# A change to a kernel

A Trainium2 kernel in raw Bass. Each change is traced through the code before it is run; then its result is given, and at the end why.

## The inputs

From the reference program:

~~~python
kernel_name = 'mk_prb_d1_jaxref_r4_c44b06'
~~~

The reference program's inputs, by name, type and shape:

~~~text
L0_attn_x: float32 [2, 2048, 256]
L0_attn_W_Q: float32 [16, 64, 256]
L0_attn_b_Q: float32 [16, 64]
L0_attn_W_K: float32 [16, 64, 256]
L0_attn_b_K: float32 [16, 64]
L0_attn_W_V: float32 [16, 64, 256]
L0_attn_b_V: float32 [16, 64]
L0_attn_W_O: float32 [16, 256, 64]
L0_attn_b_O: float32 [256]
L0_ffn_router_weight: float32 [32, 256]
L0_ffn_e_score_correction_bias: float32 [32]
L0_ffn_gate_up_proj: float32 [32, 256, 256]
L0_ffn_down_proj: float32 [32, 256, 128]
L0_ffn_shared_gate: float32 [512, 256]
L0_ffn_shared_up: float32 [512, 256]
L0_ffn_shared_down: float32 [256, 512]
~~~

## The kernel

This version passes the check below. Parts that the changes do not touch are left out, as marked.

~~~python
from contextlib import ExitStack
import concourse.bass as bass
from concourse import mybir
F32 = mybir.dt.float32
F32R = mybir.dt.float32r
BF16 = mybir.dt.bfloat16
U32 = mybir.dt.uint32
ALU = mybir.AluOpType
ACT = mybir.ActivationFunctionType
AX = mybir.AxisListType
P = 128
B, T, D = 2, 2048, 256
TOK = B * T
NT = TOK // P
DK = D // P
H, DH = 16, 64
E, K = 32, 8
I, SI = 128, 512
CAP = 512
LIMIT, SCALE, EPS = 7.0, 2.5, 1e-5
CH = 512
NC = TOK // CH
TPC = CH // P
NS = T // P
SLOTS = E * CAP
def wait_pos(eng, sem, value):
    if not isinstance(value, int) or value > 0:
        eng.wait_ge(sem, value)
def wait_apart(eng, sem, value, passed):
    if isinstance(value, int):
        wait_pos(eng, sem, value)
    else:
        eng.wait_ge(sem, value)
        eng.sem_inc(passed, 1)
class Memory:
    def __init__(self, nc, stack, tag):
        self.nc, self.stack, self.tag = nc, stack, tag
    def sb(self, name, shape, dt=F32):
        return self.stack.enter_context(self.nc.sbuf_tensor(f"{self.tag}_{name}", shape, dt))
    def ps(self, name, shape, dt=F32):
        return self.stack.enter_context(self.nc.psum_tensor(f"{self.tag}_{name}", shape, dt))
    def sem(self, name):
        return self.stack.enter_context(self.nc.semaphore(f"{self.tag}_{name}"))
    def sems(self, name, n):
        return [self.sem(f"{name}{i}") for i in range(n)]
def project_and_route(nc, io, scr, keep, ahead):
    with ExitStack() as stack:
        m = Memory(nc, stack, "pr")
        ps = m.ps("ps", [P, 8, CH])
        x_sb = m.sb("x", [P, NT, D])
        xn = m.sb("xn", [P, NT, D])
        xnT = m.sb("xnT", [P, DK, TOK])
        wq = m.sb("wq", [P, DK, H * DH])
        wk = m.sb("wk", [P, DK, H * DH])
        wv = m.sb("wv", [P, DK, H * DH])
        wg = m.sb("wg", [P, DK, SI])
        wu = m.sb("wu", [P, DK, SI])
        wd = m.sb("wd", [P, SI // P, D])
        wr = m.sb("wr", [P, DK, E])
        bq = m.sb("bq", [P, H // 2])
        bk = m.sb("bk", [P, H // 2])
        bv = m.sb("bv", [P, H * DH])
        bo = m.sb("bo", [P, D])
        eb = m.sb("eb", [P, E])
        stats = m.sb("stats", [P, NT, 6])
        moments = m.sb("moments", [P, NT, 2])
        veps = m.sb("veps", [P, NT])
        minus_half = m.sb("minus_half", [P, NT])
        rstd = m.sb("rstd", [P, NT])
        score = m.sb("score", [P, NT, E])
        mask = m.sb("mask", [P, NT, E])
        weight = m.sb("weight", [P, NT, E])
        key = m.sb("key", [P, NT, E])
        ebase = m.sb("ebase", [P, NT, E])
        tables = m.sb("tables", [P, 2, NT, E])
        ta, tb = tables[:, 0, :, :], tables[:, 1, :, :]
        maskb = m.sb("maskb", [P, NT * E], BF16)
        top = m.sb("top", [P, NT, K])
        wsum = m.sb("wsum", [P, NT])
        earlier = m.sb("earlier", [P, P], BF16)
        onesb = m.sb("onesb", [P, P], BF16)
        stage_i = m.sb("stage_i", [P, 2, K], U32)
        part_hi = m.sb("part_hi", [P, 4, CH], F32R)
        part_lo = m.sb("part_lo", [P, 4, CH], F32R)
        v_sum = m.sb("v_sum", [P, 2, 512])
        zeros = v_sum[:, :, :].rearrange("p u c -> p (u c)")
        v_parts = [part[:, 2 * i:2 * i + 2, :].rearrange("p u c -> p (u c)")
                   .rearrange("p (h a c) -> p h a c", a=2, c=DH) for part in (part_hi, part_lo) for i in range(2)]
        silu_g = score[:, :, :].rearrange("p t e -> p (t e)").rearrange("p (u c) -> p u c", c=CH)
        hid = tables[:, :, :, :].rearrange("p a t e -> p (a t e)").rearrange("p (u c) -> p u c", c=CH)
        stage_x = ebase[:, 0:2 * D // E, :].rearrange("p t e -> p (t e)").rearrange("p (q d) -> p q d", d=D)
        qk_sums = ahead["xe"][:, :, 0:CH // D, :].rearrange("p q t d -> p q (t d)")
        score_T = qk_sums[0:E, :, :]
        base = key[:, :, :].rearrange("p t e -> p (t e)").rearrange("p (t d) -> p t d", d=D)
        x_loaded = m.sems("x_loaded", 4)
        wr_loaded = m.sem("wr_loaded")
        weights_loaded = m.sem("weights_loaded")
        zero_made = m.sem("zero_made")
        zero_stored = m.sem("zero_stored")
        consts_made = m.sem("consts_made")
        stats_done = m.sem("stats_done")
        moments_done = m.sem("moments_done")
        pool_step = m.sem("pool_step")
        rstd_done = m.sem("rstd_done")
        xn_done = m.sem("xn_done")
        xt_ready = m.sem("xt_ready")
        xnT_done = m.sem("xnT_done")
        logits_done = m.sem("logits_done")
        sigmoid_done = m.sem("sigmoid_done")
        scores_turned = m.sem("scores_turned")
        score_done = m.sem("score_done")
        mask_done = m.sem("mask_done")
        counts_done = m.sem("counts_done")
        counts_read = m.sem("counts_read")
        index_done = m.sem("index_done")
        route_step = m.sem("route_step")
        staged = m.sem("staged")
        scattered = m.sems("scattered", 2)
        qk_ready = m.sem("qk_ready")
        qk_hi = m.sem("qk_hi")
        qk_lo = m.sem("qk_lo")
        qk_sum = m.sem("qk_sum")
        qk_stored = m.sems("qk_stored", 4)
        v_ready = m.sem("v_ready")
        v_summed = m.sem("v_summed")
        v_hi = m.sem("v_hi")
        v_lo = m.sem("v_lo")
        v_stored = m.sems("v_stored", 4)
        gu_ready = m.sem("gu_ready")
        silu_done = m.sem("silu_done")
        hid_done = m.sem("hid_done")
        down_ready = m.sem("down_ready")
        base_done = m.sem("base_done")
        base_stored = m.sem("base_stored")
        sp_waits, pool_waits = m.sem("sp_waits"), m.sem("pool_waits")
        block = stack.enter_context(nc.Block())
        XG = NT // 4
        ZR = SLOTS // P // 4
        N_WEIGHTS = 11
        ROUTED = 3
        ZEROS_FIRST = 10
        COUNTS_AT = 7
        def qk_units(c):
            for u in range(H):
                yield c * H + u, u, u % 2, u // 2
        @block.sync
        def _(sp):
            sp.dma_start(wr[:, :, :], io["wr"]).then_inc(wr_loaded, 16)
            for g in range(4):
                sp.dma_start(x_sb[:, g * XG:(g + 1) * XG, :],
                             io["x"][g * XG * P:(g + 1) * XG * P, :].rearrange("(t p) d -> p t d", p=P)
                             ).then_inc(x_loaded[g], 16)
            for dst, src in ((wq, io["wq"]), (wk, io["wk"]), (wv, io["wv"]), (wg, io["wg"]),
                             (wu, io["wu"]), (wd, io["wd"])):
                sp.dma_start(dst[:, :, :], src).then_inc(weights_loaded, 16)
            sp.dma_start(bq[:, :], io["bq"]).then_inc(weights_loaded, 16)
            sp.dma_start(bk[:, :], io["bk"]).then_inc(weights_loaded, 16)
            sp.dma_start(bv[:, :], io["bv"].partition_broadcast(P)).then_inc(weights_loaded, 16)
            sp.dma_start(bo[:, :], io["bo"].partition_broadcast(P)).then_inc(weights_loaded, 16)
            sp.dma_start(eb[:, :], io["eb"].partition_broadcast(P)).then_inc(weights_loaded, 16)
            sp.wait_ge(zero_made, 1)
            def zero_rows(g):
                sp.dma_start(scr["xbuf"].rearrange("(g p r) d -> g p (r d)", p=P, r=4)[g], zeros
                             ).then_inc(zero_stored, 16)
            for g in range(ZEROS_FIRST):
                zero_rows(g)
            sp.dma_start(scr["ye"][SLOTS:SLOTS + P, :], zeros[:, 0:D]).then_inc(zero_stored, 16)
            def store_qk(c):
                for n, u, is_key, pair in qk_units(c):
                    dst = scr["k" if is_key else "q"]
                    wait_apart(sp, qk_lo, n + 1, sp_waits)
                    for part, src in ((0, part_hi), (1, part_lo)):
                        sp.dma_start(dst[part, pair * P:(pair + 1) * P, bass.ds(c * CH, CH)],
                                     src[:, u % 4, :].bitcast(F32)).then_inc(qk_stored[u % 4], 16)
                    if isinstance(n, int) and n % 3 == 2:
                        zero_rows(ZEROS_FIRST + n // 3)
            for c in range(ROUTED):
                store_qk(c)
            for g in range(ZEROS_FIRST + ROUTED * H // 3, ZR):
                zero_rows(g)
            with sp.Fori(0, NC) as c:
                wait_apart(sp, base_done, c + 1, sp_waits)
                sp.dma_start(scr["base"][:, bass.ds(c * TPC, TPC), :], base[:, :, :]).then_inc(base_stored, 16)
            with sp.Fori(ROUTED, NC) as c:
                store_qk(c)
            for t in range(NT):
                for half in range(2):
                    n = 2 * t + half
                    wait_apart(sp, v_lo, n + 1, sp_waits)
                    sp.dma_start(scr["v"][half * 8:half * 8 + 8, :, t, :].rearrange("h p c -> p h c"),
                                 v_parts[n % 4].rearrange("p h a c -> p h (a c)").bitcast(F32)
                                 ).then_inc(v_stored[n % 4], 16)
            for q in range(2):
                sp.wait_ge(scattered[q], NT // 2 * K * 16)
            for e in range(2):
                load_expert(sp, io, scr, ahead, e, e)
            for n in range(4):
                sp.wait_ge(qk_stored[n], NC * H // 4 * 32)
            for n in range(4):
                sp.wait_ge(v_stored[n], 2 * NT // 4 * 16)
            sp.wait_ge(base_stored, NC * 16)
            sp.wait_ge(zero_stored, (ZR + 1) * 16)
        @block.gpsimd
        def _(pool):
            ident, n = keep["ident"], 0
            nc.gpsimd.memset(ident[:, :], 0.0)
            nc.gpsimd.memset(earlier[:, :], 1.0)
            nc.gpsimd.memset(onesb[:, :], 1.0)
            nc.gpsimd.memset(minus_half[:, :], -0.5).then_inc(pool_step, 1)
            pool.wait_ge(pool_step, 1)
            nc.gpsimd.affine_select(out=ident[:, :], in_=ident[:, :], compare_op=ALU.not_equal, fill=1.0,
                                    base=0, pattern=[[-1, P]], channel_multiplier=1)
            nc.gpsimd.affine_select(out=earlier[:, :], in_=earlier[:, :], compare_op=ALU.is_gt, fill=0.0,
                                    base=0, pattern=[[1, P]], channel_multiplier=-1)
            nc.gpsimd.iota(ebase[:, :, :], pattern=[[0, NT], [CAP, E]], base=1, channel_multiplier=0,
                           allow_small_or_imprecise_dtypes=True).then_inc(consts_made, 1)
            for g in range(4):
                tiles = slice(g * XG, (g + 1) * XG)
                wait_apart(pool, moments_done, g + 1, pool_waits)
                nc.gpsimd.tensor_scalar(veps[:, tiles], moments[:, tiles, 1], EPS, None, ALU.add
                                        ).then_inc(pool_step, 1)
                wait_apart(pool, pool_step, g + 2, pool_waits)
                nc.gpsimd.tensor_tensor(rstd[:, tiles], veps[:, tiles], minus_half[:, tiles], ALU.pow
                                        ).then_inc(rstd_done, 1)
            for c in range(ROUTED):
                for n, u, is_key, pair in qk_units(c):
                    pool.wait_ge(qk_sum, n + 1)
                    nc.gpsimd.tensor_tensor(part_lo[:, u % 4, :], qk_sums[:, u % 2, :],
                                            part_hi[:, u % 4, :].bitcast(F32), ALU.subtract).then_inc(qk_lo, 1)
            pool.wait_ge(index_done, 1)
            pool.wait_ge(zero_stored, (ZR + 1) * 16)
            def scatter(i):
                for q in range(2):
                    wait_apart(pool, scattered[q], i * (K * 16), pool_waits)
                    nc.gpsimd.tensor_copy(stage_i[:, q, :], keep["index"][:, bass.ds(2 * i + q, 1), :]
                                          .rearrange("p a k -> p (a k)"))
                    nc.gpsimd.tensor_copy(stage_x[:, q, :], xn[:, bass.ds(2 * i + q, 1), :]
                                          .rearrange("p a d -> p (a d)")).then_inc(staged, 1)
                    wait_apart(pool, staged, 2 * i + q + 1, pool_waits)
                    for k in range(K):
                        nc.gpsimd.indirect_dma_start(
                            out=scr["xbuf"][:, :],
                            out_offset=bass.IndirectOffsetOnAxis(ap=stage_i[:, q, k:k + 1], axis=0),
                            in_=stage_x[:, q, :], in_offset=None,
                            bounds_check=SLOTS - 1, oob_is_err=False).then_inc(scattered[q], 16)
            scatter(0)
            with pool.Fori(1, NT // 2) as i:
                scatter(i)
            for q in range(2):
                pool.wait_ge(scattered[q], NT // 2 * K * 16)
        @block.scalar
        def _(act):
            def sigmoid(c):
                act.wait_ge(logits_done, c + 1)
                wait_pos(act, scores_turned, c - 1)
                nc.scalar.activation(score_T[:, c % 2, :], ps[0:E, 6 + c % 2, :], ACT.Sigmoid
                                     ).then_inc(sigmoid_done, 1)
            for c in range(NC):
                for n in (2 * c, 2 * c + 1):
                    act.wait_ge(xt_ready, n + 1)
                    nc.scalar.copy(xnT[:, n % 2, c * CH:(c + 1) * CH], ps[:, n % 4, :]).then_inc(xnT_done, 1)
                if c:
                    sigmoid(c - 1)
            sigmoid(NC - 1)
            for half in range(2):
                act.wait_ge(scores_turned, (half + 1) * NC // 2)
                nc.scalar.copy(score[:, half * 16:half * 16 + 16, :],
                               ps[:, 4 + half, :].rearrange("p (t e) -> p t e", e=E)).then_inc(score_done, 1)
            def qk_high(c):
                for n, u, is_key, pair in qk_units(c):
                    bias = (bk if is_key else bq)[:, pair:pair + 1]
                    act.wait_ge(qk_ready, n + 1)
                    wait_pos(act, qk_stored[u % 4], (c * 4 + u // 4) * 32)
                    nc.scalar.activation(part_hi[:, u % 4, :], ps[:, 4 + u % 4, :], ACT.Identity, bias=bias
                                         ).then_inc(qk_hi, 1)
                    if isinstance(c, int):
                        wait_pos(act, qk_lo, n - 1)
                        nc.scalar.activation(qk_sums[:, u % 2, :], ps[:, 4 + u % 4, :], ACT.Identity, bias=bias
                                             ).then_inc(qk_sum, 1)
            for c in range(ROUTED):
                qk_high(c)
            with act.Fori(0, NC) as c:
                for u in range(4):
                    act.wait_ge(gu_ready, c * 4 + u + 1)
                    nc.scalar.activation(silu_g[:, u % 2, :], ps[:, 2 * (u % 2), :], ACT.Silu
                                         ).then_inc(silu_done, 1)
            with act.Fori(ROUTED, NC) as c:
                qk_high(c)
            for u in range(4):
                act.wait_ge(qk_stored[u], NC * H // 4 * 32)
            for n in range(2 * NT):
                act.wait_ge(v_summed, n + 1)
                wait_pos(act, v_stored[n % 4], (n // 4) * 16)
                nc.scalar.copy(v_parts[n % 4][:, :, 0, :],
                               v_sum[:, n % 2, :].rearrange("p (h c) -> p h c", c=DH)).then_inc(v_hi, 1)
        @block.vector
        def _(dve):
            nc.vector.memset(zeros, 0.0).then_inc(zero_made, 1)
            for g in range(4):
                tiles = range(g * XG, (g + 1) * XG)
                dve.wait_ge(x_loaded[g], 16)
                for t in tiles:
                    last = nc.vector.bn_stats(stats[:, t, :], x_sb[:, t, :])
                last.then_inc(stats_done, 1)
                dve.wait_ge(stats_done, g + 1)
                for t in tiles:
                    last = nc.vector.bn_aggr(moments[:, t, :], stats[:, t, :])
                last.then_inc(moments_done, 1)
                dve.wait_ge(moments_done, g + 1)
                dve.wait_ge(rstd_done, g + 1)
                for t in tiles:
                    last = nc.vector.tensor_scalar(xn[:, t, :], x_sb[:, t, :], moments[:, t, 0:1],
                                                   rstd[:, t:t + 1], ALU.subtract, ALU.mult)
                    if t % TPC == TPC - 1:
                        last.then_inc(xn_done, 1)
            steps = [0]
            def link(ins):
                steps[0] += 1
                ins.then_inc(route_step, 1)
                dve.wait_ge(route_step, steps[0])
            dve.wait_ge(score_done, 2)
            dve.wait_ge(weights_loaded, N_WEIGHTS * 16)
            link(nc.vector.tensor_tensor(key[:, :, :], score[:, :, :],
                                         eb[:, :].unsqueeze(1).to_broadcast([P, NT, E]), ALU.add))
            for t in range(NT):
                last = nc.vector.max(top[:, t, :], key[:, t, :])
            link(last)
            for t in range(NT):
                last = nc.vector.match_replace(ta[:, t, :], top[:, t, :], key[:, t, :], -3.0e38)
            link(last)
            nc.vector.tensor_tensor(maskb[:, :].rearrange("p (t e) -> p t e", e=E), ta[:, :, :], key[:, :, :],
                                    ALU.not_equal).then_inc(mask_done, 1)
            link(nc.vector.tensor_tensor(mask[:, :, :], ta[:, :, :], key[:, :, :], ALU.not_equal))
            link(nc.vector.tensor_tensor(weight[:, :, :], score[:, :, :], mask[:, :, :], ALU.mult))
            link(nc.vector.tensor_reduce(wsum[:, :], weight[:, :, :], AX.X, ALU.add))
            link(nc.vector.tensor_scalar(wsum[:, :], wsum[:, :], 1e-20, None, ALU.add))
            link(nc.vector.reciprocal(wsum[:, :], wsum[:, :]))
            link(nc.vector.tensor_tensor(weight[:, :, :], weight[:, :, :],
                                         wsum[:, :].unsqueeze(2).to_broadcast([P, NT, E]), ALU.mult))
            nc.vector.tensor_scalar(weight[:, :, :], weight[:, :, :], SCALE, None, ALU.mult)
            dve.wait_ge(counts_done, 1)
            counts = ps[:, 2:4, :].rearrange("p b (t e) -> p (b t) e", e=E)
            within = ps[:, 0:2, :].rearrange("p b (t e) -> p (b t) e", e=E)
            link(nc.vector.tensor_copy(ta[:, :, :], counts))
            a, b = ta, tb
            for s in (1, 2, 4, 8, 16):
                nc.vector.tensor_copy(b[:, 0:s, :], a[:, 0:s, :])
                link(nc.vector.tensor_tensor(b[:, s:NT, :], a[:, s:NT, :], a[:, 0:NT - s, :], ALU.add))
                a, b = b, a
            link(nc.vector.tensor_tensor(b[:, :, :], counts, a[:, :, :], ALU.subtract))
            nc.vector.tensor_tensor(a[:, :, :], within, b[:, :, :], ALU.subtract).then_inc(counts_read, 1)
            dve.wait_ge(counts_read, 1)
            link(nc.vector.scalar_tensor_tensor(out=b[:, :, :], in0=a[:, :, :], scalar=float(CAP),
                                                in1=mask[:, :, :], op0=ALU.is_lt, op1=ALU.mult))
            dve.wait_ge(consts_made, 1)
            link(nc.vector.tensor_tensor(a[:, :, :], a[:, :, :], ebase[:, :, :], ALU.add))
            link(nc.vector.tensor_tensor(key[:, :, :], a[:, :, :], b[:, :, :], ALU.mult))
            for t in range(NT):
                last = nc.vector.max(top[:, t, :], key[:, t, :])
            link(last)
            rows = ta[:, 0:K, :].rearrange("p k e -> p (k e)")
            flat = top[:, :, :].rearrange("p t k -> p (t k)")
            link(nc.vector.tensor_scalar(rows, flat, 0.0, float(SLOTS + 1), ALU.is_equal, ALU.mult))
            nc.vector.scalar_tensor_tensor(out=keep["index"][:, :, :].rearrange("p t k -> p (t k)"), in0=rows,
                                           scalar=-1.0, in1=flat, op0=ALU.add, op1=ALU.add
                                           ).then_inc(index_done, 1)
            dve.wait_ge(index_done, 1)
            for k in range(K):
                link(nc.vector.tensor_tensor(ta[:, :, :], key[:, :, :],
                                             top[:, :, k:k + 1].to_broadcast([P, NT, E]), ALU.is_equal))
                link(nc.vector.tensor_tensor(tb[:, :, :], ta[:, :, :], weight[:, :, :], ALU.mult))
                nc.vector.tensor_reduce(keep["gain"][:, :, k:k + 1], tb[:, :, :], AX.X, ALU.add)
            link(nc.vector.tensor_tensor(x_sb[:, :, :], x_sb[:, :, :],
                                         bo[:, :].unsqueeze(1).to_broadcast([P, NT, D]), ALU.add))
            def shared(c):
                for u in range(4):
                    dve.wait_ge(silu_done, c * 4 + u + 1)
                    if u == 0:
                        wait_pos(dve, down_ready, c)
                    nc.vector.tensor_tensor(hid[:, u, :], silu_g[:, u % 2, :], ps[:, 2 * (u % 2) + 1, :],
                                            ALU.mult).then_inc(hid_done, 1)
                dve.wait_ge(down_ready, c + 1)
                wait_pos(dve, base_stored, c * 16)
                for h in range(2):
                    last = nc.vector.tensor_tensor(base[:, 2 * h:2 * h + 2, :],
                                                   ps[:, 4 + h, :].rearrange("p (t d) -> p t d", d=D),
                                                   x_sb[:, bass.ds(c * TPC + 2 * h, 2), :], ALU.add)
                last.then_inc(base_done, 1)
            shared(0)
            with dve.Fori(1, NC) as c:
                shared(c)
            dve.wait_ge(qk_lo, ROUTED * H)
            with dve.Fori(ROUTED, NC) as c:
                for n, u, is_key, pair in qk_units(c):
                    bias = (bk if is_key else bq)[:, pair:pair + 1]
                    dve.wait_ge(qk_hi, n + 1)
                    nc.vector.scalar_tensor_tensor(out=part_lo[:, u % 4, :], in0=ps[:, 4 + u % 4, :], scalar=bias,
                                                   in1=part_hi[:, u % 4, :].bitcast(F32), op0=ALU.add,
                                                   op1=ALU.subtract).then_inc(qk_lo, 1)
            def v_low(n):
                dve.wait_ge(v_hi, n + 1)
                nc.vector.tensor_tensor(v_parts[n % 4][:, :, 1, :],
                                        v_sum[:, n % 2, :].rearrange("p (h c) -> p h c", c=DH),
                                        v_parts[n % 4][:, :, 0, :].bitcast(F32), ALU.subtract).then_inc(v_lo, 1)
            dve.wait_ge(zero_stored, (ZR + 1) * 16)
            for n in range(2 * NT):
                dve.wait_ge(v_ready, n + 1)
                wait_pos(dve, v_lo, n - 1)
                nc.vector.tensor_tensor(v_sum[:, n % 2, :], ps[:, n % 4, :],
                                        bv[:, (n % 2) * 512:(n % 2 + 1) * 512], ALU.add).then_inc(v_summed, 1)
                if n:
                    v_low(n - 1)
            v_low(2 * NT - 1)
        @block.tensor
        def _(pe):
            def logits(c):
                pe.wait_ge(xnT_done, 2 * c + 2)
                wait_pos(pe, sigmoid_done, c - 1)
                for k in range(DK):
                    last = nc.tensor.matmul(ps[0:E, 6 + c % 2, :], wr[:, k, :], xnT[:, k, c * CH:(c + 1) * CH],
                                            start=(k == 0), stop=(k == DK - 1))
                last.then_inc(logits_done, 1)
            def turn_scores(c):
                pe.wait_ge(sigmoid_done, c + 1)
                for t in range(c * TPC, (c + 1) * TPC):
                    last = nc.tensor.transpose(ps[:, 4 + t // 16, (t % 16) * E:(t % 16 + 1) * E],
                                               score_T[:, c % 2, t % TPC * P:(t % TPC + 1) * P],
                                               keep["ident"][0:E, 0:E])
                last.then_inc(scores_turned, 1)
            pe.wait_ge(consts_made, 1)
            for c in range(NC):
                pe.wait_ge(xn_done, c + 1)
                for k in range(DK):
                    n = 2 * c + k
                    wait_pos(pe, xnT_done, n - 3)
                    for j in range(TPC):
                        last = nc.tensor.transpose(ps[:, n % 4, j * P:(j + 1) * P],
                                                   xn[:, c * TPC + j, k * P:(k + 1) * P], keep["ident"][:, :])
                    last.then_inc(xt_ready, 1)
                if c == 0:
                    pe.wait_ge(wr_loaded, 16)
                if c:
                    logits(c - 1)
                if c > 1:
                    turn_scores(c - 2)
            logits(NC - 1)
            turn_scores(NC - 2)
            turn_scores(NC - 1)
            def counts():
                pe.wait_ge(mask_done, 1)
                for h in range(2):
                    nc.tensor.matmul(ps[:, h, :], earlier[:, :], maskb[:, h * 512:(h + 1) * 512],
                                     start=True, stop=True)
                    last = nc.tensor.matmul(ps[:, 2 + h, :], onesb[:, :], maskb[:, h * 512:(h + 1) * 512],
                                            start=True, stop=True)
                last.then_inc(counts_done, 1)
            pe.wait_ge(weights_loaded, N_WEIGHTS * 16)
            pe.wait_ge(score_done, 2)
            def qk(c):
                for n, u, is_key, pair in qk_units(c):
                    w = wk if is_key else wq
                    wait_pos(pe, qk_lo, n - 3)
                    for k in range(DK):
                        last = nc.tensor.matmul(ps[:, 4 + u % 4, :], w[:, k, pair * P:(pair + 1) * P],
                                                xnT[:, k, bass.ds(c * CH, CH)],
                                                start=(k == 0), stop=(k == DK - 1))
                    last.then_inc(qk_ready, 1)
                    if isinstance(c, int) and n == COUNTS_AT:
                        counts()
            def gate_up(c, u):
                wait_pos(pe, hid_done, c * 4 + u - 1)
                for bank, w in ((2 * (u % 2), wg), (2 * (u % 2) + 1, wu)):
                    for k in range(DK):
                        last = nc.tensor.matmul(ps[:, bank, :], w[:, k, u * P:(u + 1) * P],
                                                xnT[:, k, bass.ds(c * CH, CH)],
                                                start=(k == 0), stop=(k == DK - 1))
                last.then_inc(gu_ready, 1)
            def shared(c, following):
                for u in range(1, 4):
                    gate_up(c, u)
                if following:
                    gate_up(c + 1, 0)
                pe.wait_ge(hid_done, c * 4 + 4)
                wait_pos(pe, base_done, c)
                for j in range(TPC):
                    for u in range(4):
                        last = nc.tensor.matmul(ps[:, 4 + j // 2, (j % 2) * D:(j % 2 + 1) * D],
                                                hid[:, u, j * P:(j + 1) * P], wd[:, u, :],
                                                start=(u == 0), stop=(u == 3))
                last.then_inc(down_ready, 1)
            for c in range(ROUTED):
                qk(c)
            pe.wait_ge(counts_read, 1)
            pe.wait_ge(qk_lo, ROUTED * H)
            gate_up(0, 0)
            shared(0, True)
            with pe.Fori(1, NC - 1) as c:
                shared(c, True)
            shared(NC - 1, False)
            pe.wait_ge(base_done, NC)
            with pe.Fori(ROUTED, NC) as c:
                qk(c)
            for n in range(2 * NT):
                t, half = n // 2, n % 2
                wait_pos(pe, v_summed, n - 3)
                for k in range(DK):
                    last = nc.tensor.matmul(ps[:, n % 4, :], xnT[:, k, t * P:(t + 1) * P],
                                            wv[:, k, half * 512:(half + 1) * 512],
                                            start=(k == 0), stop=(k == DK - 1))
                last.then_inc(v_ready, 1)
def load_expert(sp, io, scr, ahead, e, q):
    sp.dma_start(ahead["xe"][:, q, :, :], scr["xbuf"][bass.ds(e * CAP, CAP), :]
                 .rearrange("(t p) d -> p t d", p=P)).then_inc(ahead["loaded"][q], 16)
    sp.dma_start(ahead["gu"][:, q, :, :], io["gu"][bass.ds(e, 1), :, :, :]
                 .rearrange("a p k o -> p (a k) o")).then_inc(ahead["loaded"][q], 16)
    sp.dma_start(ahead["dn"][:, q, :], io["dn"][bass.ds(e, 1), :, :]
                 .rearrange("a p d -> p (a d)")).then_inc(ahead["loaded"][q], 16)
def run_experts(nc, io, scr, keep, ahead):
    with ExitStack() as stack:
        m = Memory(nc, stack, "ex")
        ps = m.ps("ps", [P, 8, CH])
        CT = CAP // P
        xe, gu, dn, loaded = (ahead[name] for name in ("xe", "gu", "dn", "loaded"))
        xeT = m.sb("xeT", [P, 2, DK, CAP])
        gate = m.sb("gate", [P, 2, CAP])
        up = m.sb("up", [P, 2, CAP])
        silu_g = m.sb("silu_g", [P, 2, CAP])
        hid = m.sb("hid", [P, 2, CAP])
        dn_old = m.sb("dn_old", [P, 2, D])
        ye = m.sb("ye", [P, 2, CT, D])
        turned = m.sem("turned")
        xeT_done = m.sem("xeT_done")
        gu_ready = m.sem("gu_ready")
        gate_done = m.sem("gate_done")
        up_done = m.sem("up_done")
        silu_done = m.sem("silu_done")
        hid_done = m.sem("hid_done")
        dn_kept = m.sem("dn_kept")
        down_ready = m.sem("down_ready")
        ye_done = m.sem("ye_done")
        stored = m.sems("stored", 2)
        sp_waits, pool_waits = m.sem("sp_waits"), m.sem("pool_waits")
        block = stack.enter_context(nc.Block())
        @block.sync
        def _(sp):
            def load(i):
                for q in range(2):
                    e = 2 * i + q
                    wait_apart(sp, turned, 2 * i + q - 1, sp_waits)
                    wait_apart(sp, gu_ready, 2 * i + q - 1, sp_waits)
                    wait_apart(sp, dn_kept, 2 * i + q - 1, sp_waits)
                    load_expert(sp, io, scr, ahead, e, q)
            with sp.Fori(1, E // 2) as i:
                load(i)
        @block.gpsimd
        def _(pool):
            def store(i):
                for q in range(2):
                    e = 2 * i + q
                    wait_apart(pool, ye_done, 2 * i + q + 1, pool_waits)
                    pool.dma_start(scr["ye"][bass.ds(e * CAP, CAP), :].rearrange("(t p) d -> p t d", p=P),
                                   ye[:, q, :, :]).then_inc(stored[q], 16)
            with pool.Fori(0, E // 2) as i:
                store(i)
            for q in range(2):
                pool.wait_ge(stored[q], E // 2 * 16)
        @block.scalar
        def _(act):
            def turn(i, q):
                n = 2 * i + q
                act.wait_ge(turned, n + 1)
                nc.scalar.copy(xeT[:, q, :, :], ps[:, 0:2, :]).then_inc(xeT_done, 1)
            def down(i, q):
                n = 2 * i + q
                act.wait_ge(down_ready, n + 1)
                wait_pos(act, stored[q], i * 16)
                nc.scalar.copy(ye[:, q, :, :].rearrange("p t d -> p (t d)"),
                               ps[:, 2:4, :].rearrange("p b c -> p (b c)")).then_inc(ye_done, 1)
            def silu(i, q):
                n = 2 * i + q
                act.wait_ge(gate_done, n + 1)
                nc.scalar.activation(silu_g[:, q, :], gate[:, q, :], ACT.Silu).then_inc(silu_done, 1)
            for q in range(2):
                turn(0, q)
                silu(0, q)
            def both(i):
                for q in range(2):
                    turn(i, q)
                    down(i - 1, q)
                    silu(i, q)
            both(1)
            with act.Fori(2, E // 2) as i:
                both(i)
            for q in range(2):
                down(E // 2 - 1, q)
        @block.vector
        def _(dve):
            def hidden(i):
                for q in range(2):
                    n = 2 * i + q
                    dve.wait_ge(gu_ready, n + 1)
                    wait_pos(dve, down_ready, n - 1)
                    nc.vector.tensor_copy(dn_old[:, q, :], dn[:, q, :]).then_inc(dn_kept, 1)
                    nc.vector.tensor_scalar(gate[:, q, :], ps[:, 4 + 2 * q, :], LIMIT, None, ALU.min
                                            ).then_inc(gate_done, 1)
                    nc.vector.tensor_scalar(up[:, q, :], ps[:, 5 + 2 * q, :], LIMIT, -LIMIT, ALU.min, ALU.max
                                            ).then_inc(up_done, 1)
                    dve.wait_ge(up_done, n + 1)
                    dve.wait_ge(silu_done, n + 1)
                    nc.vector.tensor_tensor(hid[:, q, :], silu_g[:, q, :], up[:, q, :], ALU.mult
                                            ).then_inc(hid_done, 1)
            hidden(0)
            with dve.Fori(1, E // 2) as i:
                hidden(i)
        @block.tensor
        def _(pe):
            def turn(i, q):
                pe.wait_ge(loaded[q], i * 48 + 48)
                wait_pos(pe, xeT_done, 2 * i + q)
                for k in range(DK):
                    for t in range(CT):
                        last = nc.tensor.transpose(ps[:, k, t * P:(t + 1) * P],
                                                   xe[:, q, t, k * P:(k + 1) * P], keep["ident"][:, :])
                last.then_inc(turned, 1)
            def gate_up(i, q):
                n = 2 * i + q
                pe.wait_ge(xeT_done, n + 1)
                wait_pos(pe, up_done, n - 1)
                for side in range(2):
                    for k in range(DK):
                        last = nc.tensor.matmul(ps[:, 4 + 2 * q + side, :], gu[:, q, k, side * I:(side + 1) * I],
                                                xeT[:, q, k, :], start=(k == 0), stop=(k == DK - 1))
                last.then_inc(gu_ready, 1)
            def down(i, q):
                n = 2 * i + q
                pe.wait_ge(hid_done, n + 1)
                pe.wait_ge(dn_kept, n + 1)
                wait_pos(pe, ye_done, n)
                for t in range(CT):
                    last = nc.tensor.matmul(ps[:, 2 + t // 2, (t % 2) * D:(t % 2 + 1) * D],
                                            hid[:, q, t * P:(t + 1) * P], dn_old[:, q, :], start=True, stop=True)
                last.then_inc(down_ready, 1)
            for q in range(2):
                turn(0, q)
                gate_up(0, q)
            def both(i):
                for q in range(2):
                    turn(i, q)
                    down(i - 1, q)
                    gate_up(i, q)
            both(1)
            with pe.Fori(2, E // 2) as i:
# ... lines 653 to 655 left out
GT = 4
TILES = T // P
GROUPS = TILES // GT
PV_LAG = GT + 1
OUT_LAG = 2 * GT + 1
LAST = OUT_LAG + TILES
BANK = (4, 5, 7, 7)
FREED = (4, 4, 3, 1)
OUT_BANK = 4
BACK = (1, 1, 1, 2)
def attend(nc, io, scr, keep):
    with ExitStack() as stack:
# ... lines 668 to 736 left out
        def over_heads(eng, body):
            for b in range(B):
                for s in slots(b, 0):
                    body(b, 0, s)
                with eng.Fori(1, H - 1) as h:
                    for s in slots(b, h):
                        body(b, h, s)
                for s in slots(b, H - 1):
                    body(b, H - 1, s)
        @block.sync
        def _(sp):
            def load_q(b, h, g):
                group = (b * H + h) * GROUPS + g
                wait_apart(sp, scored, 2 * GT * (group - 1), sp_waits)
                for part, dst in ((0, q_hh), (1, q_ll)):
                    src = scr["q"][part, bass.ds(h * DH, DH), b * T + g * CH:b * T + (g + 1) * CH]
                    for rows_ in (slice(0, DH), slice(DH, P)):
                        sp.dma_start(dst[rows_, g % 2, :].bitcast(F32), src).then_inc(q_loaded[g % 2], 16)
            def load_k(b, h, side):
                head = b * H + h
                wait_apart(sp, scored, 2 * ((head - 1) * TILES + (side + 1) * TILES // 2), sp_waits)
                for part in range(2):
                    sp.dma_start(k_hl[part * DH:(part + 1) * DH, side, :].bitcast(F32),
                                 scr["k"][part, bass.ds(h * DH, DH), b * T:(b + 1) * T]).then_inc(k_loaded[side], 16)
            def load_v(b, h, quarter):
                wait_apart(sp, pv_done, GT * ((b * H + h) * GROUPS - 1) + quarter + 1, sp_waits)
                tiles = slice(quarter * GT, (quarter + 1) * GT)
                sp.dma_start(v_hl[:, tiles, :].bitcast(F32),
                             scr["v"][bass.ds(h, 1), :, b * NS + quarter * GT:b * NS + (quarter + 1) * GT, :]
                             .rearrange("a p t c -> p (a t) c")).then_inc(v_loaded[quarter], 16)
            def load_wo(b, h, side):
                wait_apart(sp, projected, (b * H + h) * TILES - TILES // 2 * (1 - side), sp_waits)
                sp.dma_start(wo[:, side, :], io["wo"][bass.ds(h, 1), :, :].rearrange("a p d -> p (a d)")
                             ).then_inc(wo_loaded[side], 16)
            def head_loads(b, h, following):
                load_q(b, h, 1)
                load_k(b, h, 1)
                load_wo(b, h, 0)
                for quarter in range(GT):
                    load_v(b, h, quarter)
                load_q(b, h, 2)
                load_q(b, h, 3)
                load_wo(b, h, 1)
                if following is not None:
                    load_k(*following, 0)
                    load_q(*following, 0)
# ... lines 783 to 795 left out
        def _(pool):
            def gather(n, k):
                nc.gpsimd.indirect_dma_start(
                    out=rows[:, k % 4, :], out_offset=None, in_=scr["ye"][:, :],
                    in_offset=bass.IndirectOffsetOnAxis(ap=g_index[:, k:k + 1], axis=0),
                    bounds_check=SLOTS, oob_is_err=True).then_inc(gathered, 16)
            with pool.Fori(0, NT) as n:
# ... lines 803 to 809 left out
                for r in range(2):
# ... lines 811 to 815 left out
                    for k in range(4):
                        nc.gpsimd.tensor_scalar(rows[:, k, :], rows[:, k, :], g_gain[:, 4 * r + k:4 * r + k + 1],
                                                None, ALU.mult).then_inc(g_step, 1)
                        wait_apart(pool, g_step, n * (2 * K) + 8 * r + 2 * k + 1, pool_waits)
                        nc.gpsimd.tensor_tensor(rest[:, :], rest[:, :], rows[:, k, :], ALU.add).then_inc(g_step, 1)
                        wait_apart(pool, g_step, n * (2 * K) + 8 * r + 2 * k + 2, pool_waits)
                pool.dma_start(scr["rest"][:, bass.ds(n, 1), :].rearrange("p a d -> p (a d)"), rest[:, :]
# ... lines 823 to 835 left out
            def transpose(s, unit):
                n = (s["tile"] - BACK[unit]) * GT + unit
                if unit % 2 == 0:
                    pe.wait_ge(exp_done, 2 * s["tile"] - 1 + unit // 2)
                wait_pos(pe, low_done, n + 1 - FREED[unit])
                if BANK[unit] == OUT_BANK and s["out"]:
                    wait_pos(pe, added, s["out"][0] * GT + s["out"][2])
                for j in range(GT):
                    t = unit * GT + j
                    last = nc.tensor.transpose(ps[:, BANK[unit], j * P:(j + 1) * P],
                                               prob[:, (s["s"] - BACK[unit]) % 2, t * P:(t + 1) * P], keep["ident"][:, :])
                last.then_inc(turned, 1)
# ... lines 848 to 876 left out
            def project(s):
                group, g, j, behind = s["out"]
                n = group * GT + j
                if j == 0:
                    pe.wait_ge(oT_done, group + 1)
                    pe.wait_ge(wo_loaded[g // 2], 16 * (s["head"] + (0 if behind else 1)))
                wait_pos(pe, added, n)
                if s["turn"]:
                    pe.wait_ge(low_done, (s["tile"] - 1) * GT + 1)
                nc.tensor.matmul(ps[:, OUT_BANK, 0:D], oT[:, g % 2, j * P:(j + 1) * P], wo[:, g // 2, :],
                                 start=True, stop=True).then_inc(projected, 1)
# ... lines 888 to 906 left out
            def high(s, unit):
                i = s["s"] - BACK[unit]
                n = (s["tile"] - BACK[unit]) * GT + unit
                act.wait_ge(turned, n + 1)
                nc.scalar.copy(pT_hi[:, i // GT % 2, unit * GT:(unit + 1) * GT, i % GT * P:(i % GT + 1) * P],
                               ps[:, BANK[unit], :].rearrange("p (t c) -> p t c", c=P)).then_inc(high_done, 1)
            def exponent(s, half):
                i, tile = s["s"], s["tile"]
                if half == 0:
                    act.wait_ge(max_done, tile + 1)
                wait_pos(act, turned, GT * (tile - 2) + 2 * half + 2)
                nc.scalar.activation(prob[:, i % 2, half * 1024:(half + 1) * 1024],
                                     ps[:, 2 * half:2 * half + 2, :].rearrange("p b c -> p (b c)"),
                                     ACT.Exp, bias=neg_max[:, i % 2:i % 2 + 1], scale=DH ** -0.5,
                                     accum_out=half_sum[:, i % TILES, half:half + 1]).then_inc(exp_done, 1)
# ... lines 922 to 937 left out
        def _(dve):
            def low(s, unit):
                i = s["s"] - BACK[unit]
                n = (s["tile"] - BACK[unit]) * GT + unit
                dve.wait_ge(high_done, n + 1)
                where = (slice(None), i // GT % 2, slice(unit * GT, (unit + 1) * GT), slice(i % GT * P, (i % GT + 1) * P))
                nc.vector.tensor_tensor(pT_lo[where], ps[:, BANK[unit], :].rearrange("p (t c) -> p t c", c=P),
                                        pT_hi[where].bitcast(F32), ALU.subtract).then_inc(low_done, 1)
            def maximum(s, half):
                i, tile = s["s"], s["tile"]
                dve.wait_ge(scored, 2 * tile + half + 1)
                nc.vector.tensor_reduce(half_max[:, i % 2, half:half + 1], ps[:, 2 * half:2 * half + 2, :],
                                        AX.XY, ALU.max).then_inc(max_step, 1)
                if half == 1:
                    dve.wait_ge(max_step, 2 * tile + 2)
                    wait_pos(dve, exp_done, 2 * (tile - 1))
                    nc.vector.tensor_scalar(neg_max[:, i % 2:i % 2 + 1], half_max[:, i % 2, 0:1],
                                            half_max[:, i % 2, 1:2], -(DH ** -0.5), ALU.max, ALU.mult
                                            ).then_inc(max_done, 1)
            def body(b, h, s):
# ... lines 958 to 970 left out
                if s["out"]:
# ... lines 972 to 981 left out
                    nc.vector.scalar_tensor_tensor(out=acc[:, t, :], in0=ps[:, OUT_BANK, 0:D], scalar=inv[:, t:t + 1],
                                                   in1=acc[:, t, :], op0=ALU.mult, op1=ALU.add
                                                   ).then_inc(added, 1)
                    if isinstance(head, int) and (head - behind + 1) == H:
                        dve.wait_ge(rest_loaded[t % 2], 16 * (t // 2 + 1))
                        dve.wait_ge(added, n + 1)
                        nc.vector.tensor_tensor(acc[:, t, :], acc[:, t, :], rest_t[:, t % 2, :], ALU.add
                                                ).then_inc(finished, 1)
                if s["pv"] and s["pv"][2] == 0:
# ... lines 991 to 993 left out
                    dve.wait_ge(exp_done, 2 * GT * (group + 1))
                    nc.vector.tensor_tensor(total[:, tiles], half_sum[:, tiles, 0], half_sum[:, tiles, 1], ALU.add
                                            ).then_inc(sum_step, 1)
                    dve.wait_ge(sum_step, group + 1)
                    nc.vector.reciprocal(inv[:, tiles], total[:, tiles]).then_inc(inv_done, 1)
            over_heads(dve, body)
def build(nc, io):
    scr = {
        "xbuf": nc.dram_tensor("xbuf", (SLOTS, D), F32, kind="Internal").ap(),
        "ye": nc.dram_tensor("ye", (SLOTS + P, D), F32, kind="Internal").ap(),
        "q": nc.dram_tensor("q_parts", (2, H * DH, TOK), F32, kind="Internal").ap(),
        "k": nc.dram_tensor("k_parts", (2, H * DH, TOK), F32, kind="Internal").ap(),
        "v": nc.dram_tensor("v_parts", (H, P, NT, P), F32, kind="Internal").ap(),
        "base": nc.dram_tensor("base", (P, NT, D), F32, kind="Internal").ap(),
        "rest": nc.dram_tensor("rest", (P, NT, D), F32, kind="Internal").ap(),
# ... lines 1009 to 1027 left out
def kernel(**inputs):
# ... lines 1029 to 1032 left out
    def halves(w):
        return w.T.reshape(DK, P, -1).transpose(1, 0, 2)
    wo = a["L0_attn_W_O"].transpose(0, 2, 1)
    gu = a["L0_ffn_gate_up_proj"].transpose(0, 2, 1).reshape(E, DK, P, 2 * I)
    laid = {
# ... lines 1038 to 1043 left out
        "bv": a["L0_attn_b_V"].reshape(H * DH),
        "bo": a["L0_attn_b_O"],
        "wo": np.concatenate([wo, wo], axis=1),
        "wr": halves(a["L0_ffn_router_weight"]),
# ... lines 1048 to 1056 left out
    for name, v in laid.items():
        v = np.ascontiguousarray(v)
        arrays[f"in_{name}"] = v
        io[name] = nc.dram_tensor(f"in_{name}", v.shape, mybir.dt.from_np(v.dtype), kind="ExternalInput").ap()
    io["out"] = nc.dram_tensor("out", (TOK, D), F32, kind="ExternalOutput").ap()
# ... lines 1062 to 1065 left out
~~~

## The check

Each version is built for the chip and then run in the instruction-level simulator with its race detector on. The run must end, and the outputs must be finite and agree with the reference within bounds. A version can fail by a data race, a semaphore race, a deadlock, NaN or inf, wrong values, a read of memory that it has not written, or a refusal by the build. The simulator fills memory that was never written with NaN and refuses most reads of bytes that still belong to an earlier tile. The race detector takes semaphore waits and drains, with what follows from them, as order. Queue order serves between TensorE's matmuls and transposes, except in the row-tile case below; on another engine it does not order a compute instruction's write after an earlier compute instruction's read, whatever the distance. It also counts as data races, when nothing orders them, two engines on one PSUM bank and 32-partition quadrant, reads included; two matmuls from different row tiles of one tiling mode into one bank and quadrant; and two Pool instructions in which different Q7 cores both read or both write the same 16 partitions, the cores being counted from each operand's start partition. A wait on an engine's compute instruction covers its earlier compute instructions. Most reads of SBUF or PSUM bytes last written under another tensor's name are refused, padding included.

## Change 1, to the kernel above

~~~diff
--- before.py
+++ after.py
@@ -137,7 +137,7 @@
         XG = NT // 4
         ZR = SLOTS // P // 4
         N_WEIGHTS = 11
-        ROUTED = 3
+        ROUTED = 2
         ZEROS_FIRST = 10
         COUNTS_AT = 7
         def qk_units(c):
@@ -318,8 +318,11 @@
                 steps[0] += 1
                 ins.then_inc(route_step, 1)
                 dve.wait_ge(route_step, steps[0])
+            dve.wait_ge(xn_done, NC)
+            dve.wait_ge(weights_loaded, N_WEIGHTS * 16)
+            link(nc.vector.tensor_tensor(x_sb[:, :, :], x_sb[:, :, :],
+                                         bo[:, :].unsqueeze(1).to_broadcast([P, NT, D]), ALU.add))
             dve.wait_ge(score_done, 2)
-            dve.wait_ge(weights_loaded, N_WEIGHTS * 16)
             link(nc.vector.tensor_tensor(key[:, :, :], score[:, :, :],
                                          eb[:, :].unsqueeze(1).to_broadcast([P, NT, E]), ALU.add))
             for t in range(NT):
@@ -370,8 +373,6 @@
                                              top[:, :, k:k + 1].to_broadcast([P, NT, E]), ALU.is_equal))
                 link(nc.vector.tensor_tensor(tb[:, :, :], ta[:, :, :], weight[:, :, :], ALU.mult))
                 nc.vector.tensor_reduce(keep["gain"][:, :, k:k + 1], tb[:, :, :], AX.X, ALU.add)
-            link(nc.vector.tensor_tensor(x_sb[:, :, :], x_sb[:, :, :],
-                                         bo[:, :].unsqueeze(1).to_broadcast([P, NT, D]), ALU.add))
             def shared(c):
                 for u in range(4):
                     dve.wait_ge(silu_done, c * 4 + u + 1)
@@ -491,8 +492,8 @@
             for c in range(ROUTED):
                 qk(c)
             pe.wait_ge(counts_read, 1)
+            gate_up(0, 0)
             pe.wait_ge(qk_lo, ROUTED * H)
-            gate_up(0, 0)
             shared(0, True)
             with pe.Fori(1, NC - 1) as c:
                 shared(c, True)
~~~

### Trace

1. The hunks, in order.
 - `ROUTED = 2`: moves the static/dynamic split of the q/k chunks on SP, Pool, ACT, DVE and PE, and the zero-row schedule. It touches `qk_lo`, `qk_sum`, `qk_stored`, `zero_stored` and banks 4-7.
 - DVE: waits on `xn_done` and `weights_loaded`, then the `x_sb += bo` add, linked, before the routing.
 - DVE: the same add and its link are removed after the `gain` loop.
 - PE: `gate_up(0, 0)`, which uses banks 0 and 1, now stands before the `qk_lo` wait.

2. Zero rows. `ZR` = 16384/128/4 = 32. Static n now runs 0..31, and `n % 3 == 2` holds for n = 2, 5, ..., 29. That gives g = 10 + 0..9 = 10..19. The tail is `range(10 + 32//3, 32)` = 20..31, after 0..9 were sent at the start. All 32 groups are sent once, and the `ye` row block makes 33. `(ZR + 1) * 16` is met exactly.

3. Could `qk_lo` be met by different increments? Pool makes 1..32 (two chunks of 16). DVE makes the rest, after `dve.wait_ge(qk_lo, ROUTED * H)` = 32. Dynamic PE waits at c=2 are 29, 30, 31, 32, then 33 at u=4; the last, n=127, is 124. SP waits 33 first in its loop. Values up to 32 come from Pool alone and higher ones from DVE alone, so that closes.

4. Slots at the new boundary. At c=2, u=0 ACT waits `qk_stored[0]` for (2*4+0)*32 = 256. The static part gave 8 units on each slot with two DMAs of 16 each, which is 256. `part_hi` and `part_lo` slots are therefore drained before ACT rewrites the one and, through `qk_hi`, DVE rewrites the other. A middle trip, c=5, u=6, waits (20+1)*32 = 672 for 21 earlier pairs on slot 2. The last, c=7, u=15, waits (28+3)*32 = 992, for 31 earlier pairs; the final total is 32*32.

5. `qk_sums` lies in `ahead["xe"]`. Its last Pool read is n=31, covered by `qk_lo` 32, which SP awaits in static `store_qk(1)` before `load_expert`. Closed.

6. Does the early add rewrite `x_sb` under a reader? Readers are `bn_stats` and the `xn` operations, all on DVE. `xn_done` is incremented at `t % TPC == TPC - 1`, 32/4 = 8 = `NC` times. The wait for 8 covers every earlier DVE instruction. `bo` is one of 6 + 5 = 11 weight loads, and 11*16 is awaited in full. Its consumer `shared` comes after the link. The transposes read `xn`, not `x_sb`. No value changes, since `xn` was formed before the add.

7. Can those waits block? The weight DMAs are issued by SP without a wait in front of them. `xn_done` depends on DVE itself and Pool's `rstd_done`, and neither needs the scores. PE continues with transposes meanwhile. No cycle.

8. What did the removed link carry? It covered the last `tensor_reduce(keep["gain"]..., tb...)`, which has no link of its own. `hid` overlays `tables`: u=0,1 fall in `ta`, u=2,3 in `tb`. Is the k=7 read of `tb` still ordered before `hid[:, 2, :]`? DVE first waits `silu_done` 3, which needs `gu_ready` 3. PE's `gate_up(0, 2)` waits `hid_done` 0*4+2-1 = 1. That increment is on the DVE instruction for u=0, issued after the reduce, and a wait on it covers the reduce. So the chain reduce, `hid_done` 1, `gu_ready` 3, `silu_done` 3, write of `tb` holds.

9. The other aliases there: `ta` is last read by the linked multiply into `tb`, so u=0 and u=1 may write. `key`, which `base` overlays, is last read by a linked `is_equal`. `weight` is not rewritten.

10. Early `gate_up(0, 0)`. It writes banks 0 and 1, and its `hid_done` wait of -1 vanishes. Those banks last held `within`, whose read carries `counts_read`, and `pe.wait_ge(counts_read, 1)` still precedes it. ACT, still in q/k work, reads banks 4-7. `wg`, `wu` and `xnT` were awaited earlier by PE. The PSUM page of the Trainium skill states collisions per bank and quadrant; here the banks differ.

11. Could the first `Silu` overwrite `score` too soon, as `silu_g` overlays it? `score` is last read by the linked multiply into `weight`, before `counts_read`. `gu_ready` 1 follows that, so the write is ordered. `gate_up(0, 1)` and the down matmuls on banks 4 and 5 remain behind `qk_lo` 32, which implies that ACT's reads for units 0..31 are done.

12. Progress after the split: PE finishes `qk(1)`, Pool's 32 subtractions finish, `shared` runs, SP stores `base` before its dynamic q/k loop, and PE waits `base_done` 8 before the same loop. The orders agree across engines.

13. The riskiest new access is the unlinked `tb` read before `hid[:, 2, :]`, closed by `wait_pos(pe, hid_done, c * 4 + u - 1)`. No fault was met, and the forecast is a pass.

Verdict before the run: it passes the check (chance of passing: 92 in 100).

### Result

The version passed the check.

## Why change 1 passed

A near version failed with a data race:

~~~text
RaceCondition: Single-core race (core 0)
WRITE(pr_x) without proper synchronization with prior op READ(pr_x) which is DVE instruction #90, but this WRITE is only synchronized with DVE instructions through #89.
Prior Instruction I-1423 : DVE TensorScalarPtr wait:S[pr_rstd_done]>=4 out=[dt.float32@pr_xn_set+6144:[[8192, 128], [1, 256]]] in=[dt.float32@pr_x_set+6144:[[8192, 128], [1, 256]], dt.float32@pr_moments_set+48:[[64, 128], [1, 1]], dt.float32@pr_rstd_set+24:[[32, 128], [1, 1]]] op0=AluOpType.subtract reverse0=False op1=AluOpType.mult reverse1=False apply_transpose=False is_tensor_scalar_addr=False is_scalar_tensor_tensor=False is_tensor_tensor_scan=False negate_second_output=False 
[cut]
~~~

From that version to this one:

~~~diff
--- before.py
+++ after.py
@@ -319,4 +319,5 @@
                 ins.then_inc(route_step, 1)
                 dve.wait_ge(route_step, steps[0])
+            dve.wait_ge(xn_done, NC)
             dve.wait_ge(weights_loaded, N_WEIGHTS * 16)
             link(nc.vector.tensor_tensor(x_sb[:, :, :], x_sb[:, :, :],
~~~

The place most easily broken is the in-place add into `x_sb`, now issued right after the normalisation that reads `x_sb`. At the old place many `link` waits on `route_step`, on later DVE instructions, covered those reads. At the new place `dve.wait_ge(xn_done, NC)` must do it. `xn_done` reaches 8 on the tile 31 `tensor_scalar`, and by the check's rule a wait on an engine's compute instruction covers its earlier compute instructions.

The near version lacks exactly that line. Its message names DVE #90, reading `pr_x` at offset 6144. In elements that is tile 24, since 6144/256 = 24; `moments` 48/2 and `rstd` 24 agree. The DVE count fits: one `memset`, 72 instructions for three groups, then 8 `bn_stats` and 8 `bn_aggr` make 89, which `moments_done` 4 covers. So tile 24 is the first of the eight reads left uncovered.

The deciding rule is the check's, borne out by the message: DVE queue order does not order a write after an earlier read. The Vector page of the Trainium skill measures stale same-engine reads after writes, not this direction; the near version on a chip is not run.

The trace in hindsight. Step 6 decided it: it pairs the moved add with the DVE reads of `x_sb` and closes on `xn_done` 8, just what the near version lacks. Step 13 named the `tb` read before `hid[:, 2, :]` as riskiest; the runs show the `x_sb` add as the place that fails without its wait. The pass settles, for the simulator, the doubts over the 32/33 boundary of `qk_lo`, the unlinked `tensor_reduce` and the early `gate_up(0, 0)`. No step rested on left-out lines.

To carry over. When an in-place DVE write is moved up to just after the DVE instructions that read the same buffer, find a semaphore wait that covers the last of those reads, because the waits that covered them at the old place may now come later.
